# A change to a kernel

A Trainium2 kernel in raw Bass. Each change is traced through the code before it is run; then its result is given, and at the end why.

## The inputs

The reference program's inputs, by name, type and shape:

~~~text
L0_attn_x: float32 [2, 2048, 128]
L0_attn_wq: float32 [128, 128]
L0_attn_bq: float32 [128]
L0_attn_wk: float32 [128, 128]
L0_attn_bk: float32 [128]
L0_attn_wv: float32 [128, 128]
L0_attn_bv: float32 [128]
L0_ffn_router_w: float32 [128, 8]
L0_ffn_router_b: float32 [8]
L0_ffn_expert_w: float32 [8, 128, 128]
L0_ffn_expert_b: float32 [8, 128]
L1_attn_ln1_g: float32 [128]
L1_attn_ln1_b: float32 [128]
L1_attn_ln2_g: float32 [128]
L1_attn_ln2_b: float32 [128]
L1_attn_rms_in_w: float32 [128]
L1_attn_Wq: float32 [128, 128]
L1_attn_Wk: float32 [128, 128]
L1_attn_Wv: float32 [128, 256]
L1_attn_conv_q_w: float32 [128, 4]
L1_attn_conv_k_w: float32 [128, 4]
L1_attn_conv_v_w: float32 [256, 4]
L1_attn_Wa: float32 [128, 4]
L1_attn_dt_bias: float32 [4]
L1_attn_A_log: float32 [4]
L1_attn_Wb: float32 [128, 4]
L1_attn_Wg: float32 [128, 256]
L1_attn_o_norm_w: float32 [64]
L1_attn_Wo: float32 [256, 128]
L1_attn_W2: float32 [128, 128]
L1_attn_b2: float32 [128]
L1_ffn_gate_w: float32 [128, 8]
L1_ffn_gate_b: float32 [8]
L1_ffn_w1: float32 [8, 128, 512]
L1_ffn_b1: float32 [8, 512]
L1_ffn_w2: float32 [8, 512, 128]
L1_ffn_b2: float32 [8, 128]
~~~

## The kernel

This version passes the check below. Parts that the changes do not touch are left out, as marked.

~~~python
import concourse.bass as bass
from concourse import mybir
from contextlib import ExitStack
F32 = mybir.dt.float32
F32R = mybir.dt.float32r
ALU = mybir.AluOpType
ACT = mybir.ActivationFunctionType
AX = mybir.AxisListType
P = 128
B, S, D = 2, 2048, 128
TILES = B * S // P
GT = 4
GROUPS = TILES // GT
GW = GT * P
E = 8
F = 512
FC = F // P
LN_EPS = 1e-5
# ... lines 19 to 55 left out
    def link(self, ins):
        self.eng.wait_ge(self.sem, self.mark(ins))
    def link_alone(self, ins):
        wait_alone(self.eng, self.passed, self.sem, self.mark(ins))
def three_products(pe_nc, out, left, right, start=True, stop=True, skip=False):
    (lh, ll), (rh, rl) = left, right
    for n, (a, b) in enumerate(((lh, rh), (lh, rl), (ll, rh))):
        ins = pe_nc.tensor.matmul(out, a, b, start=(start and n == 0), stop=(stop and n == 2),
# ... lines 64 to 69 stand in the diff
        self.stats, self.mv = sb("stats", [P, TILES, 6]), sb("mean_var", [P, TILES, 2])
        self.veps, self.rstd, self.power = sb("var_eps", [P, TILES]), sb("rstd", [P, TILES]), sb("power", [P, TILES])
        self.xn = sb("xn", [P, 2, GT, D])
        self.power_ready, self.var_ready, self.veps_ready, self.rstd_ready = (
            sem("power_ready"), sem("var_ready"), sem("veps_ready"), sem("rstd_ready"))
        self.xn_ready, self.xt_ready = sem("xn_ready"), sem("xt_ready")
    def rows(self, g):
# ... lines 77 to 99 stand in the diff
            row = lambda ap: ap.rearrange("p o d -> p (o d)")
            ins = self.nc.vector.tensor_scalar(self.xn[:, par, t, :], row(self.X[:, tile, :]),
                                               row(self.mv[:, tile, 0:1]), self.rstd[:, tile],
                                               ALU.subtract, ALU.mult)
        ins.then_inc(self.xn_ready, 1)
    def tensor_transpose(self, pe, g, par):
        pe.wait_ge(self.xn_ready, g + 1)
        for t in range(GT):
            ins = self.nc.tensor.transpose(self.psum[:, self.banks[par], t * P:(t + 1) * P],
# ... lines 109 to 114 stand in the diff
        self.stats, self.mv = sb("stats", [P, TILES, 6]), sb("mean_var", [P, TILES, 2])
        self.veps, self.rstd, self.power = sb("var_eps", [P, TILES]), sb("rstd", [P, TILES]), sb("power", [P, TILES])
        self.xn = sb("xn", [P, 2, GT, D])
        self.power_ready, self.var_ready, self.veps_ready, self.rstd_ready = (
            sem("power_ready"), sem("var_ready"), sem("veps_ready"), sem("rstd_ready"))
        self.xn_ready, self.xt_ready = sem("xn_ready"), sem("xt_ready")
    def rows(self, g):
# ... lines 122 to 144 stand in the diff
            row = lambda ap: ap.rearrange("p o d -> p (o d)")
            ins = self.nc.vector.tensor_scalar(self.xn[:, par, t, :], row(self.X[:, tile, :]),
                                               row(self.mv[:, tile, 0:1]), self.rstd[:, tile],
# ... lines 148 to 154 left out
        ins.then_inc(self.xt_ready, 1)
class Router(WholeFront):
    def __init__(self, ctx, sem, nc, name, X, ident, psum, W, router_w, router_b):
# ... lines 158 to 164 stand in the diff
        self.one, self.two, self.tmp = (sb(n, [P, TILES, E]) for n in ("one", "two", "tmp"))
        self.top, self.tot, self.pick = (sb(n, [P, TILES]) for n in ("top", "total", "pick"))
        self.coef = sb("coef", [P, TILES, E])
        self.coefT = sb("coefT", [P, 2, P])
        self.bdiag = sb("bdiag", [P, TILES // 2 * D])
        self.diag_zero, self.bias_loaded = sem("diag_zero"), sem("bias_loaded")
        self.high_ready, self.xT_ready, self.low_ready = sem("high_ready"), sem("xT_ready"), sem("low_ready")
        self.logits_ready, self.logits_used = sem("logits_ready"), sem("logits_used")
        self.shifted_ready, self.exp_ready, self.coef_ready = sem("shifted_ready"), sem("exp_ready"), sem("coef_ready")
        self.ct_ready, self.coefT_ready, self.bias_ready, self.bias_used = (
            sem("ct_ready"), sem("coefT_ready"), sem("bias_ready"), sem("bias_used"))
    def flat(self, t, g):
        return t[:, bass.ds(g, 1), :].rearrange("p o d -> p (o d)")
    def each(self, ap):
        return ap.unsqueeze(2).to_broadcast([P, TILES, E])
    def vector_front(self, dve, chain):
        nc = self.nc
        def low(g, par):
            dve.wait_ge(self.high_ready, g + 1)
            nc.vector.tensor_tensor(self.flat(self.xl, g), self.psum[:, self.banks[par], :],
                                    self.flat(self.xh, g).bitcast(F32), ALU.subtract).then_inc(self.low_ready, 1)
        def add_bias(g, par):
            dve.wait_ge(self.logits_ready, g + 1)
            nc.vector.tensor_tensor(
                self.lg[:, bass.ts(g, GT), :],
                self.psum[:, self.LOGITS[par], 0:GT * E].rearrange("p (t e) -> p t e", e=E),
                self.router_b.unsqueeze(1).to_broadcast([P, GT, E]), ALU.add).then_inc(self.logits_used, 1)
        self.vector_stats(dve, chain)
        self.vector_normalize(dve, 0, 0, first=True)
        self.vector_normalize(dve, 1, 1, first=True)
# ... lines 195 to 215 left out
    def vector_top1(self, dve, chain):
        v = self.nc.vector
        self.vector_best(chain)
        dve.wait_ge(self.exp_ready, 1)
        chain.link(v.tensor_reduce(self.tot[:], self.ex[:], AX.X, ALU.add))
        chain.link(v.reciprocal(self.top[:], self.tot[:]))
        v.scalar_tensor_tensor(self.coef[:], self.one[:], 0.5, self.each(self.top[:]), ALU.mult, ALU.mult)\
            .then_inc(self.coef_ready, 1)
    def vector_top2(self, dve, chain):
        v, one, two, tmp, ex = self.nc.vector, self.one, self.two, self.tmp, self.ex
        self.vector_best(chain)
        chain.link(v.scalar_tensor_tensor(tmp[:], one[:], -3e38, self.lg[:], ALU.mult, ALU.add))
        chain.link(v.tensor_reduce(self.top[:], tmp[:], AX.X, ALU.max))
        chain.link(v.tensor_tensor(two[:], tmp[:], self.each(self.top[:]), ALU.is_equal))
        self.vector_first(chain, two)
        chain.link(v.tensor_tensor(one[:], one[:], two[:], ALU.add))
        dve.wait_ge(self.exp_ready, 1)
        chain.link(v.tensor_tensor(one[:], one[:], ex[:], ALU.mult))
        chain.link(v.tensor_reduce(self.tot[:], one[:], AX.X, ALU.add))
# ... lines 235 to 247 stand in the diff
    def sync_bias(self, sp, bias):
        sp.wait_ge(self.diag_zero, 1)
        for t in range(TILES // 2):
            sp.dma_start(self.bdiag[t * E:(t + 1) * E, t * D:(t + 1) * D], bias).then_inc(self.bias_loaded, 16)
    def scalar_front(self, act):
        nc = self.nc
        def parts(g, par):
            act.wait_ge(self.xt_ready, g + 1)
            nc.scalar.activation(self.xT[:, par, :], self.psum[:, self.banks[par], :], ACT.Copy)\
                .then_inc(self.xT_ready, 1)
            nc.scalar.activation(self.flat(self.xh, g), self.psum[:, self.banks[par], :], ACT.Copy)\
                .then_inc(self.high_ready, 1)
        with act.Fori(0, GROUPS // 2) as j:
# ... lines 261 to 265 left out
    def scalar_coef_rows(self, act):
        act.wait_ge(self.ct_ready, 1)
        self.nc.scalar.activation(self.coefT[:].rearrange("p a b -> p (a b)"), self.psum[:, self.CT, 0:2 * P], ACT.Copy)\
            .then_inc(self.coefT_ready, 1)
    def tensor_front(self, pe):
        nc = self.nc
        def logits(g, par, first=False):
            pe.wait_ge(self.xT_ready, g + 1)
            if not first:
                pe.wait_ge(self.logits_used, g - 1)
            for t in range(GT):
                tok = slice(t * P, (t + 1) * P)
                ins = nc.tensor.matmul(self.psum[:, self.LOGITS[par], t * E:(t + 1) * E], self.xT[:, par, tok],
# ... lines 279 to 282 left out
        for par in range(2):
            logits(par, par, first=True)
            pe.wait_ge(self.low_ready, par + 1)
            self.tensor_transpose(pe, par + 2, par)
        with pe.Fori(1, GROUPS // 2 - 1) as j:
            for par in range(2):
                logits(j * 2 + par, par)
                pe.wait_ge(self.low_ready, j * 2 + par + 1)
                self.tensor_transpose(pe, j * 2 + par + 2, par)
# ... lines 292 to 298 stand in the diff
            ins = nc.tensor.transpose(self.psum[:, self.CT, n * P:(n + 1) * P],
# ... lines 300 to 313 stand in the diff
        sem = Semaphores(ctx, nc, name)
        ro = Router(ctx, sem, nc, name, X, ident, psum, W, W.rw[:], W.rb[:])
        coef = ro.coef
        sh, sl = sb("staged_high", [P, 2, GW], F32R), sb("staged_low", [P, 2, GW], F32R)
# ... lines 318 to 320 left out
        staged, experts_ready, side_ready, pairs_ready, total_ready, x_ready, added = (
            sem("staged"), sem("experts_ready"), sem("side_ready"), sem("pairs_ready"), sem("total_ready"),
            sem("x_ready"), sem("added"))
# ... lines 324 to 327 left out
        with nc.Block() as block:
            @block.vector
            def _(dve):
                chain = Chain(dve, dve_chain, W.passed)
                def combine(g, n):
                    last = {}
                    for e in range(E // 2):
                        for k in (n, n + 1):
                            if e == 0:
                                dve.wait_ge(experts_ready, g * GT + k + 1)
                            else:
                                dve.wait_ge(dve_chain, last[k])
                            x = ro.flat(X, g * GT + k)
                            ins = nc.vector.scalar_tensor_tensor(x, out(k, e), weight(g * GT + k, e), x,
                                                                 ALU.mult, ALU.add)
                            if e < E // 2 - 1:
                                last[k] = chain.mark(ins)
                            else:
                                ins.then_inc(x_ready, 1)
                def add_side(g, n):
                    for k in (n, n + 1):
                        dve.wait_ge(total_ready, g * GT + k + 1)
                        dve.wait_ge(x_ready, g * GT + k + 1)
                        x = ro.flat(X, g * GT + k)
# ... lines 352 to 358 stand in the diff
                    combine(g, 2)
                    add_side(g, 0)
                    combine(g + 1, 0)
                    add_side(g, 2)
                chain.leave(GROUPS - 1)
# ... lines 364 to 374 stand in the diff
                    if not first or k >= 2:
                        pool.wait_ge(total_ready, t - 1)
                    nc.gpsimd.tensor_tensor(pairs[:, k % 2], side[:, k, 0:2, :], side[:, k, 2:4, :], ALU.add)\
                        .then_inc(pairs_ready, 1)
                    pool.wait_ge(pairs_ready, t + 1)
                    if not first:
                        pool.wait_ge(added, t - 3)
# ... lines 382 to 403 stand in the diff
            def _(sp):
# ... lines 405 to 410 stand in the diff
                    if not first:
                        act.wait_ge(pairs_ready, t - 3)
                    for e in range(E // 2, E):
# ... lines 414 to 425 stand in the diff
            def _(pe):
                def experts(g, par, k, first=False):
                    tok = slice(k * P, (k + 1) * P)
                    if not first:
                        pe.wait_ge(x_ready, g * GT + k - 3)
                        pe.wait_ge(side_ready, (g * GT + k - 3) * (E // 2))
                    for half in range(2):
                        cols = slice(half * 4 * D, (half + 1) * 4 * D)
                        ins = three_products(nc, psum[:, 2 * k + half, :], (sh[:, par, tok], sl[:, par, tok]),
                                             (W.ewh[:, cols], W.ewl[:, cols]))
                    ins.then_inc(experts_ready, 1)
                ro.tensor_front(pe)
# ... lines 438 to 445 stand in the diff
                for k in range(GT):
                    experts(1, 1, k)
                with pe.Fori(1, GROUPS // 2) as j:
                    for par in range(2):
# ... lines 450 to 455 stand in the diff
    QT = S // P
    with ExitStack() as ctx:
        sb = lambda n, s, dt=F32: ctx.enter_context(nc.sbuf_tensor(f"{name}_{n}", s, dt))
# ... lines 459 to 462 left out
        xh, xl, xT = sb("xh", [P, 2, GW], F32R), sb("xl", [P, 2, GW], F32R), sb("xT", [P, 2, GW])
# ... lines 464 to 471 left out
        xT_ready, high_ready, low_ready = sem("xT_ready"), sem("high_ready"), sem("low_ready")
# ... lines 473 to 475 left out
        staged, scores_ready, nbias_ready, exp_ready = (
            sem("staged"), sem("scores_ready"), sem("nbias_ready"), sem("exp_ready"))
        pt_ready, pT_even, pT_odd, out_ready, x_done = (
            sem("pt_ready"), sem("pT_even"), sem("pT_odd"), sem("out_ready"), sem("x_done"))
        with nc.Block() as block:
            @block.vector
            def _(dve):
                chain = Chain(dve, dve_chain, W.passed)
                def low(g, par):
                    dve.wait_ge(high_ready, g + 1)
                    nc.vector.tensor_tensor(xl[:, par, :], psum[:, XB[par], :], xh[:, par, :].bitcast(F32),
                                            ALU.subtract).then_inc(low_ready, 1)
# ... lines 488 to 549 left out
            def _(pool):
                def stage(i, par):
                    cols = bass.ts(i, P)
                    nc.gpsimd.tensor_copy(qsh[:, par, :], qh[:, cols])
                    nc.gpsimd.tensor_copy(qsl[:, par, :], ql[:, cols]).then_inc(staged, 1)
# ... lines 555 to 565 left out
            def _(act):
                def parts(g, par):
                    act.wait_ge(fr.xt_ready, g + 1)
                    nc.scalar.activation(xT[:, par, :], psum[:, XB[par], :], ACT.Copy).then_inc(xT_ready, 1)
                    nc.scalar.activation(xh[:, par, :], psum[:, XB[par], :], ACT.Copy).then_inc(high_ready, 1)
# ... lines 571 to 584 left out
                def even(i, c):
                    act.wait_ge(pt_ready, i * NC + c + 1)
                    nc.scalar.activation(pT[:, c, :], psum[:, TB[c % 2], :], ACT.Copy).then_inc(pT_even, 1)
# ... lines 588 to 609 left out
            def _(pe):
                def project(g, par, first=False):
# ... lines 612 to 620 left out
                    pe.wait_ge(low_ready, g + 1)
# ... lines 622 to 624 left out
                def scores(i, par, b, c, first=False):
                    if c == 0:
                        pe.wait_ge(staged, i + 1)
# ... lines 628 to 678 left out
                for b in range(B):
                    with pe.Fori(b * QT // 2, (b + 1) * QT // 2 - 1) as j:
# ... lines 681 to 684 left out
def second_mixture(nc, name, X, ident, neg_half, psum, W, A):
    with ExitStack() as ctx:
# ... lines 687 to 689 left out
        ro = Router(ctx, sem, nc, name, X, ident, psum, W, W.gw[:], W.gb[:])
        coef, flat = ro.coef, ro.flat
        w1, w2 = sb("w1", [P, E, F]), sb("w2", [P, E, FC * D])
        w1h, w1l = sb("w1h", [P, 2, F], F32R), sb("w1l", [P, 2, F], F32R)
        h = sb("h", [P, 2, FC, GW])
        dve_chain = sem("dve_chain")
        w1_loaded, w2_loaded = sem("w1_loaded"), sem("w2_loaded")
        w_high, w_low = sem("w_high"), sem("w_low")
        up_ready, h_ready, y_ready, y_used = sem("up_ready"), sem("h_ready"), sem("y_ready"), sem("y_used")
        with nc.Block() as block:
            @block.vector
            def _(dve):
# ... lines 702 to 708 stand in the diff
                    for t in range(GT):
                        x = flat(X, g * GT + t)
                        c = coef[:, bass.ds(g * GT + t, 1), bass.ds(e, 1)].rearrange("p o d -> p (o d)")
# ... lines 712 to 723 stand in the diff
                    wait_alone(pool, W.passed, w_high, e + 1)
                    nc.gpsimd.tensor_tensor(w1l[:, par, :], flat(w1, e), w1h[:, par, :].bitcast(F32),
                                            ALU.subtract).then_inc(w_low, 1)
                ro.gpsimd_front(pool)
                with pool.Fori(0, E // 2) as j:
# ... lines 729 to 731 left out
            def _(sp):
                for half in range(2):
                    es = slice(half * E // 2, (half + 1) * E // 2)
                    sp.dma_start(w1[:, es, :], A["L1_ffn_w1"][es].rearrange("e p f -> p e f")).then_inc(w1_loaded, 16)
                for half in range(2):
                    es = slice(half * E // 2, (half + 1) * E // 2)
# ... lines 738 to 740 left out
                ro.sync_bias(sp, A["L1_ffn_b2"])
            @block.scalar
            def _(act):
                def high(e, par):
                    nc.scalar.activation(w1h[:, par, :], flat(w1, e), ACT.Copy).then_inc(w_high, 1)
# ... lines 746 to 756 left out
                def expert(e, par_e, ahead=True):
                    with act.Fori(0, GROUPS // 2) as i:
                        hidden(e, i * 2, 0)
                        hidden(e, i * 2 + 1, 1)
                    if ahead:
                        high(e + 2, par_e)
                with act.Fori(0, E // 2 - 1) as j:
                    expert(j * 2, 0)
                    expert(j * 2 + 1, 1)
                expert(E - 2, 0, ahead=False)
                expert(E - 1, 1, ahead=False)
            @block.tensor
            def _(pe):
                def up(e, g, c, par_e):
                    x = [flat(a, g) for a in (ro.xh, ro.xl)]
                    cols = slice(c * P, (c + 1) * P)
                    three_products(nc, psum[:, HB[c], :], (w1h[:, par_e, cols], w1l[:, par_e, cols]), x)\
                        .then_inc(up_ready, 1)
                def down(e, g, c, par):
                    if c == 0:
                        pe.wait_ge(y_used, e * GROUPS + g + 1)
                    for t in range(GT):
                        tok = slice(t * P, (t + 1) * P)
# ... lines 780 to 782 left out
                    if c == FC - 1:
                        ins.then_inc(y_ready, 1)
                ro.tensor_front(pe)
# ... lines 786 to 793 stand in the diff
                        pe.wait_ge(h_ready, (e * GROUPS + g) * FC + c + 1)
# ... lines 795 to 813 stand in the diff
KEY, VAL = H * KD, H * VD
CONV = 4
RMS_EPS = 1e-6
NQ = TILES * H
def row_stats(nc, eng, chain, stats, mv, src):
    for t in range(GT):
        ins = nc.vector.bn_stats(stats[:, t, :], src[:, t, :])
    chain.link_alone(ins)
    for t in range(GT):
        ins = nc.vector.bn_aggr(mv[:, t, :], stats[:, t, :])
    return ins
def inverse_root(nc, pool, passed, sem, count, out, src, tmp, scale, eps, power):
    nc.gpsimd.tensor_scalar(tmp, src, scale, eps, ALU.mult, ALU.add).then_inc(sem, 1)
    wait_alone(pool, passed, sem, count + 1)
    nc.gpsimd.tensor_tensor(out, tmp, power, ALU.pow).then_inc(sem, 1)
def delta_inputs(nc, X, ident, neg_half, psum, W, M):
    with ExitStack() as ctx:
        sb = lambda n, s, dt=F32: ctx.enter_context(nc.sbuf_tensor(f"in_{n}", s, dt))
        sem = Semaphores(ctx, nc, "in")
        stats, mv = sb("stats", [P, GT, 6]), sb("mv", [P, GT, 2])
# ... lines 834 to 855 left out
        with nc.Block() as block:
            @block.vector
            def _(dve):
                chain = Chain(dve, dve_chain, W.passed)
                dve.wait_ge(wloaded, 16 * M.n_loads)
                with dve.Fori(0, B) as b:
                    chain.turn(b, 1 + (GROUPS // B) * 15)
                    chain.link_alone(nc.vector.memset(cv[:, :, GW:GW + CONV - 1], 0.0))
                    with dve.Fori(0, GROUPS // B) as j:
                        chain.turn(j, 15)
                        g = b * (GROUPS // B) + j
                        x, rows = X[:, bass.ts(g, GT), :], bass.ts(g, GT)
                        row_stats(nc, dve, chain, stats, mv, x).then_inc(mv_ready, 1)
# ... lines 869 to 875 left out
                        row_stats(nc, dve, chain, stats, mv, h0).then_inc(mv_ready, 1)
# ... lines 877 to 882 left out
                        nc.vector.tensor_tensor(y[:], y[:], tiles4(M.ln1b[:]), ALU.add).then_inc(y_ready, 1)
# ... lines 884 to 887 left out
                        nc.vector.tensor_copy(cv[:, :, 0:CONV - 1], cv[:, :, GW:GW + CONV - 1]).then_inc(halo_ready, 1)
# ... lines 889 to 897 left out
                        for c in range(4):
                            dve.wait_ge(th_ready, g * 4 + c + 1)
                            nc.vector.scalar_tensor_tensor(th[:, c, :], th[:, c, :], 1.0, acc[:, c, :],
                                                           ALU.add, ALU.mult).then_inc(s2_ready, 1)
# ... lines 902 to 945 left out
            def _(act):
                act.wait_ge(wloaded, 16 * M.n_loads)
                with act.Fori(0, GROUPS) as g:
# ... lines 949 to 953 left out
                    nc.scalar.activation(hT[:], psum[:, TB, :], ACT.Copy, scale=M.rmsw[:]).then_inc(hT_ready, 1)
                    act.wait_ge(halo_ready, g + 1)
                    for c in range(4):
                        act.wait_ge(proj_ready, g * 4 + c + 1)
                        nc.scalar.activation(cv[:, c, CONV - 1:], psum[:, c, :], ACT.Copy).then_inc(cv_ready, 1)
# ... lines 959 to 1009 left out
def delta_decays(nc, psum, M):
    with ExitStack() as ctx:
# ... lines 1012 to 1019 left out
        flat = lambda t: t[:].rearrange("p t h -> p (t h)")
        def bc(ap):
            return ap.unsqueeze(1).to_broadcast([P, TILES, H])
        with nc.Block() as block:
# ... lines 1024 to 1049 left out
            def _(act):
# ... lines 1051 to 1054 left out
                for n, dst in enumerate((M.gam, M.kap, tot)):
                    act.wait_ge(pe_ready, n + 1)
                    nc.scalar.activation(flat(dst), psum[:, n, 0:NQ], ACT.Exp).then_inc(tot_ready, 1)
# ... lines 1058 to 1066 left out
def delta_scan(nc, ident, psum, M):
    with ExitStack() as ctx:
# ... lines 1069 to 1077 left out
        T, TT, X = sb("T", [P, U, 32]), sb("TT", [P, U, 32]), sb("X", [P, U, 32])
# ... lines 1079 to 1104 left out
        with nc.Block() as block:
# ... lines 1106 to 1141 left out
            def _(act):
                a_ = nc.scalar
                with act.Fori(0, STEPS) as i:
                    a_.activation(ks[:], pair(M.k, i), ACT.Copy)
                    a_.activation(qs[:], pair(M.q, i), ACT.Copy).then_inc(staged, 1)
                    for bb in range(B):
                        act.wait_ge(t4_ready, i * B + bb + 1)
                        a_.activation(T4[:, bb].rearrange("p a b -> p (a b)"), psum[:, bb, :], ACT.Copy).then_inc(T4_ready, 1)
# ... lines 1150 to 1154 left out
                    a_.activation(X2[96:128], bank(XB, 32)[96:128], ACT.Copy).then_inc(X2b_ready, 1)
                    act.wait_ge(y2_ready, i + 1)
                    a_.activation(T64[32:64, :, 0:32], bank(YB, 32)[32:64], ACT.Copy, scale=-1.0).then_inc(T64_ready, 1)
                    a_.activation(TTf[64:96, :, 96:128], bank(2, 32)[64:96], ACT.Copy, scale=-1.0).then_inc(TT2_ready, 1)
                    act.wait_ge(y3_ready, i + 1)
                    a_.activation(TTf[0:64, :, 64:128], bank(0, 64)[0:64], ACT.Copy, scale=-1.0).then_inc(TTf_ready, 1)
                    for bb in range(B):
                        act.wait_ge(uw_ready, i * B + bb + 1)
                        a_.activation(Wn[:, bb * H:(bb + 1) * H, :],
                                      psum[:, 1 + bb, 0:H * (VD + KD)].rearrange("p (u k) -> p u k", k=VD + KD)[:, :, VD:],
                                      ACT.Copy).then_inc(Wn_ready, 1)
                    act.wait_ge(wt_ready, i + 1)
                    a_.activation(WT[:].rearrange("p a b -> p (a b)"), psum[:, 3, 0:B * P], ACT.Copy).then_inc(WT_ready, 1)
                    act.wait_ge(o_ready, i + 1)
                    a_.activation(pair(M.v, i), psum[:, 6, :].rearrange("p (b v) -> p b v", b=B), ACT.Copy).then_inc(o_used, 1)
                    act.wait_ge(S_ready, (i + 1) * 2)
            @block.vector
            def _(dve):
# ... lines 1173 to 1176 left out
                with dve.Fori(0, STEPS) as i:
# ... lines 1178 to 1188 left out
                    dve.wait_ge(x_ready, i * LEVELS + 1)
# ... lines 1190 to 1193 left out
                    for l in range(1, LEVELS):
                        dve.wait_ge(x_ready, i * LEVELS + l + 1)
# ... lines 1196 to 1218 left out
                    for bb in range(B):
                        v.scalar_tensor_tensor(Sd[:, bb, :], Sd[:, bb, :], M.dec[:, bass.ds(bb * STEPS + i, 1)], St[:, bb, :],
                                               ALU.mult, ALU.add).then_inc(S_ready, 1)
                ch.leave(STEPS)
            @block.tensor
            def _(pe):
# ... lines 1225 to 1232 left out
                with pe.Fori(0, STEPS) as i:
                    pe.wait_ge(staged, i + 1)
# ... lines 1235 to 1245 left out
                    for bb in range(B):
                        for h in range(H):
                            rows = slice(32 * h, 32 * h + 32)
# ... lines 1249 to 1253 left out
                    blocks(XB, lambda u, n, blk: Lt[blk, u, blk], lambda u, blk: M.eye32[blk]).then_inc(x_ready, 1)
                    for l in range(1, LEVELS):
                        wait_alone(pe, M.passed, T_ready, i * LEVELS + l)
                        blocks(XB, lambda u, n, blk: Lt[blk, u, blk], lambda u, blk: T[blk, u, :]).then_inc(x_ready, 1)
# ... lines 1258 to 1315 left out
def delta_outputs(nc, X, ident, neg_half, psum, W, M):
    with ExitStack() as ctx:
# ... lines 1318 to 1323 left out
        stats, mv, r2 = sb("stats", [P, GT, 6]), sb("mv", [P, GT, 2]), sb("r2", [P, GT])
# ... lines 1325 to 1333 left out
        with nc.Block() as block:
            @block.vector
            def _(dve):
# ... lines 1337 to 1339 left out
                with dve.Fori(0, GROUPS) as g:
                    ch.turn(g, LINKS)
                    rows = bass.ts(g, GT)
                    dve.wait_ge(sq_ready, g + 1)
                    v.tensor_reduce(ss[:], by_head(sq[:]), AX.X, ALU.add).then_inc(ss_ready, 1)
# ... lines 1345 to 1349 left out
                    v.tensor_tensor(o1[:], o1[:], M.gate[:, rows, :], ALU.mult).then_inc(o1_ready, 1)
# ... lines 1351 to 1358 left out
                    row_stats(nc, dve, ch, stats, mv, x1).then_inc(mv_ready, 1)
# ... lines 1360 to 1364 left out
                    v.tensor_tensor(y[:], y[:], tiles4(M.ln2b[:]), ALU.add).then_inc(y_ready, 1)
# ... lines 1366 to 1385 left out
            def _(act):
                with act.Fori(0, GROUPS) as g:
                    nc.scalar.activation(sq[:], M.v[:, bass.ts(g, GT), :], ACT.Square).then_inc(sq_ready, 1)
                    act.wait_ge(ot_ready, g + 1)
                    nc.scalar.activation(oT[:], psum[:, 0:2, :], ACT.Copy).then_inc(oT_ready, 1)
                    act.wait_ge(ht_ready, g + 1)
                    nc.scalar.activation(hT[:], psum[:, 3, :], ACT.Copy).then_inc(hT_ready, 1)
# ... lines 1393 to 1422 left out
        M.mean, M.rstd = sb("mean", [P, TILES, 1]), sb("rstd", [P, TILES])
# ... lines 1424 to 1434 left out
        M.upto, M.after, M.ones = (consts[:, n * P:(n + 1) * P] for n in range(3))
# ... lines 1436 to 1457 left out
    upto, after, ones = r <= c, r > c, np.ones((P, P))
# ... lines 1459 to 1464 left out
def build(nc, A, out, phases=(0,1,2,3,4,5)):
    ctx = ExitStack()
    with ctx:
        sb = lambda n, s, dt=F32: ctx.enter_context(nc.sbuf_tensor(n, s, dt))
        sem = lambda n: ctx.enter_context(nc.semaphore(n))
        X = sb("X", [P, TILES, D])
        ident = sb("ident", [P, P])
        neg_half = sb("neg_half", [P, GT])
        psum = ctx.enter_context(nc.psum_tensor("psum", [P, 8, 512], F32))
# ... lines 1474 to 1489 left out
        w_high, w_low = sem("w_high"), sem("w_low")
        x_dram = A["L0_attn_x"].rearrange("b (t p) d -> p (b t) d", p=P)
        with nc.sbuf_tensor("ew", [P, E * D], F32) as ew, nc.Block() as block:
# ... lines 1493 to 1518 left out
            def _(act):
                act.wait_ge(w_loaded, 192)
                nc.scalar.activation(W.ewh[:], ew[:], ACT.Copy).then_inc(w_high, 1)
# ... lines 1522 to 1524 left out
                for n, h in enumerate((W.wqh, W.wkh, W.wv)):
                    nc.scalar.activation(h[:], psum[:, 0, n * D:(n + 1) * D], ACT.Copy).then_inc(w_high, 1)
# ... lines 1527 to 1535 left out
            def _(dve):
                dve.wait_ge(w_high, 1)
                nc.vector.tensor_tensor(W.ewl[:], ew[:], W.ewh[:].bitcast(F32), ALU.subtract).then_inc(w_low, 1)
                dve.wait_ge(w_high, 4)
                for n, (h, l) in enumerate(((W.wqh, W.wql), (W.wkh, W.wkl))):
                    nc.vector.tensor_tensor(l[:], psum[:, 0, n * D:(n + 1) * D], h[:].bitcast(F32),
                                            ALU.subtract).then_inc(w_low, 1)
# ... lines 1543 to 1581 left out
~~~

## The check

Each version is built for the chip and then run in the instruction-level simulator with its race detector on. The run must end, and the outputs must be finite and agree with the reference within bounds. A version can fail by a data race, a semaphore race, a deadlock, NaN or inf, wrong values, a read of memory that it has not written, or a refusal by the build. The simulator fills memory that was never written with NaN and refuses most reads of bytes that still belong to an earlier tile.

## Change 1, to the kernel above

~~~diff
--- before.py
+++ after.py
@@ -64,6 +64,7 @@
                                   skip_group_check=skip)
     return ins
 class WholeFront:
+    PARTS = slice(0, 2 * GT), slice(2 * GT, TILES)
     def __init__(self, ctx, sem, nc, name, X, ident, psum, banks, passed):
         self.nc, self.X, self.ident, self.psum, self.banks, self.passed = nc, X, ident, psum, banks, passed
         sb = lambda n, s, dt=F32: ctx.enter_context(nc.sbuf_tensor(f"{name}_{n}", s, dt))
@@ -77,23 +78,29 @@
         return self.X[:, bass.ts(g, GT), :]
     def vector_stats(self, dve, chain):
         nc = self.nc
-        for t in range(TILES):
-            ins = nc.vector.bn_stats(self.stats[:, t, :], self.X[:, t, :])
-        chain.link(ins)
-        for t in range(TILES):
-            ins = nc.vector.bn_aggr(self.mv[:, t, :], self.stats[:, t, :])
-        ins.then_inc(self.var_ready, 1)
-        dve.wait_ge(self.rstd_ready, 1)
+        for part in self.PARTS:
+            for t in range(part.start, part.stop):
+                ins = nc.vector.bn_stats(self.stats[:, t, :], self.X[:, t, :])
+            chain.link(ins)
+            for t in range(part.start, part.stop):
+                ins = nc.vector.bn_aggr(self.mv[:, t, :], self.stats[:, t, :])
+            ins.then_inc(self.var_ready, 1)
     def gpsimd_rstd(self, pool):
         nc = self.nc
         nc.gpsimd.memset(self.power[:], -0.5).then_inc(self.power_ready, 1)
         pool.wait_ge(self.power_ready, 1)
-        pool.wait_ge(self.var_ready, 1)
-        nc.gpsimd.tensor_scalar(self.veps[:], self.mv[:, :, 1], LN_EPS, None, ALU.add).then_inc(self.veps_ready, 1)
-        pool.wait_ge(self.veps_ready, 1)
-        nc.gpsimd.tensor_tensor(self.rstd[:], self.veps[:], self.power[:], ALU.pow).then_inc(self.rstd_ready, 1)
+        for n, part in enumerate(self.PARTS):
+            pool.wait_ge(self.var_ready, n + 1)
+            nc.gpsimd.tensor_scalar(self.veps[:, part], self.mv[:, part, 1], LN_EPS, None, ALU.add)\
+                .then_inc(self.veps_ready, 1)
+            pool.wait_ge(self.veps_ready, n + 1)
+            nc.gpsimd.tensor_tensor(self.rstd[:, part], self.veps[:, part], self.power[:, part], ALU.pow)\
+                .then_inc(self.rstd_ready, 1)
     def vector_normalize(self, dve, g, par, first=False):
-        if not first:
+        if first:
+            dve.wait_ge(self.rstd_ready, 1)
+        else:
+            dve.wait_ge(self.rstd_ready, 2)
             dve.wait_ge(self.xt_ready, g - 1)
         for t in range(GT):
             tile = bass.ds(g * GT + t, 1)
@@ -109,6 +116,7 @@
                                            self.xn[:, par, t, :], self.ident[:])
         ins.then_inc(self.xt_ready, 1)
 class WholeFront:
+    PARTS = slice(0, 2 * GT), slice(2 * GT, TILES)
     def __init__(self, ctx, sem, nc, name, X, ident, psum, banks, passed):
         self.nc, self.X, self.ident, self.psum, self.banks, self.passed = nc, X, ident, psum, banks, passed
         sb = lambda n, s, dt=F32: ctx.enter_context(nc.sbuf_tensor(f"{name}_{n}", s, dt))
@@ -122,23 +130,29 @@
         return self.X[:, bass.ts(g, GT), :]
     def vector_stats(self, dve, chain):
         nc = self.nc
-        for t in range(TILES):
-            ins = nc.vector.bn_stats(self.stats[:, t, :], self.X[:, t, :])
-        chain.link(ins)
-        for t in range(TILES):
-            ins = nc.vector.bn_aggr(self.mv[:, t, :], self.stats[:, t, :])
-        ins.then_inc(self.var_ready, 1)
-        dve.wait_ge(self.rstd_ready, 1)
+        for part in self.PARTS:
+            for t in range(part.start, part.stop):
+                ins = nc.vector.bn_stats(self.stats[:, t, :], self.X[:, t, :])
+            chain.link(ins)
+            for t in range(part.start, part.stop):
+                ins = nc.vector.bn_aggr(self.mv[:, t, :], self.stats[:, t, :])
+            ins.then_inc(self.var_ready, 1)
     def gpsimd_rstd(self, pool):
         nc = self.nc
         nc.gpsimd.memset(self.power[:], -0.5).then_inc(self.power_ready, 1)
         pool.wait_ge(self.power_ready, 1)
-        pool.wait_ge(self.var_ready, 1)
-        nc.gpsimd.tensor_scalar(self.veps[:], self.mv[:, :, 1], LN_EPS, None, ALU.add).then_inc(self.veps_ready, 1)
-        pool.wait_ge(self.veps_ready, 1)
-        nc.gpsimd.tensor_tensor(self.rstd[:], self.veps[:], self.power[:], ALU.pow).then_inc(self.rstd_ready, 1)
+        for n, part in enumerate(self.PARTS):
+            pool.wait_ge(self.var_ready, n + 1)
+            nc.gpsimd.tensor_scalar(self.veps[:, part], self.mv[:, part, 1], LN_EPS, None, ALU.add)\
+                .then_inc(self.veps_ready, 1)
+            pool.wait_ge(self.veps_ready, n + 1)
+            nc.gpsimd.tensor_tensor(self.rstd[:, part], self.veps[:, part], self.power[:, part], ALU.pow)\
+                .then_inc(self.rstd_ready, 1)
     def vector_normalize(self, dve, g, par, first=False):
-        if not first:
+        if first:
+            dve.wait_ge(self.rstd_ready, 1)
+        else:
+            dve.wait_ge(self.rstd_ready, 2)
             dve.wait_ge(self.xt_ready, g - 1)
         for t in range(GT):
             tile = bass.ds(g * GT + t, 1)
@@ -158,7 +172,7 @@
         super().__init__(ctx, sem, nc, name, X, ident, psum, (0, 1), W.passed)
         sb = lambda n, s, dt=F32: ctx.enter_context(nc.sbuf_tensor(f"{name}_{n}", s, dt))
         self.W, self.router_w, self.router_b = W, router_w, router_b
-        self.LOGITS, self.CT = (6, 7), 6
+        self.LOGITS, self.CT, self.BIAS = (6, 7), 6, (6, 7)
         self.xh, self.xl = sb("xh", [P, GROUPS, GW], F32R), sb("xl", [P, GROUPS, GW], F32R)
         self.xT = sb("xT", [P, 2, GW])
         self.lg, self.ex = sb("logits", [P, TILES, E]), sb("exps", [P, TILES, E])
@@ -235,13 +249,11 @@
         chain.link(v.reciprocal(self.top[:], self.tot[:]))
         v.scalar_tensor_tensor(self.coef[:], one[:], 0.5, self.each(self.top[:]), ALU.mult, ALU.mult)\
             .then_inc(self.coef_ready, 1)
-    def vector_bias(self, dve):
-        for g in range(GROUPS):
-            dve.wait_ge(self.bias_ready, g + 1)
-            x = self.rows(g)
-            self.nc.vector.tensor_tensor(x, self.psum[:, 4 + g % 4, :].rearrange("p (t d) -> p t d", d=D), x, ALU.add)\
-                .then_inc(self.bias_used, 1)
-        dve.wait_ge(self.bias_used, GROUPS)
+    def vector_bias(self, dve, g):
+        dve.wait_ge(self.bias_ready, g + 1)
+        x = self.rows(g)
+        self.nc.vector.tensor_tensor(x, self.psum[:, self.BIAS[g % 2], :].rearrange("p (t d) -> p t d", d=D), x,
+                                     ALU.add).then_inc(self.bias_used, 1)
     def gpsimd_front(self, pool):
         self.gpsimd_rstd(pool)
         self.nc.gpsimd.memset(self.bdiag[:], 0.0).then_inc(self.diag_zero, 1)
@@ -292,7 +304,7 @@
         logits(GROUPS - 2, 0)
         logits(GROUPS - 1, 1)
         pe.wait_ge(self.low_ready, GROUPS)
-    def tensor_bias(self, pe):
+    def tensor_coef(self, pe):
         nc = self.nc
         pe.wait_ge(self.coef_ready, 1)
         for n in range(2):
@@ -300,14 +312,15 @@
                                       self.coef[:, n * TILES // 2:(n + 1) * TILES // 2, :]
                                       .rearrange("p t e -> p (t e)"), self.ident[:])
         ins.then_inc(self.ct_ready, 1)
-        pe.wait_ge(self.coefT_ready, 1)
-        pe.wait_ge(self.bias_loaded, TILES // 2 * 16)
-        for g in range(GROUPS):
-            if g >= 4:
-                pe.wait_ge(self.bias_used, g - 3)
-            n, q = g // 4, g % 4
-            nc.tensor.matmul(self.psum[:, 4 + g % 4, :], self.coefT[:, n, :], self.bdiag[:, q * GW:(q + 1) * GW],
-                             start=True, stop=True).then_inc(self.bias_ready, 1)
+    def tensor_bias(self, pe, g):
+        if g == 0:
+            pe.wait_ge(self.coefT_ready, 1)
+            pe.wait_ge(self.bias_loaded, TILES // 2 * 16)
+        if g >= 2:
+            pe.wait_ge(self.bias_used, g - 1)
+        n, q = g // (GROUPS // 2), g % (GROUPS // 2)
+        self.nc.tensor.matmul(self.psum[:, self.BIAS[g % 2], :], self.coefT[:, n, :],
+                              self.bdiag[:, q * GW:(q + 1) * GW], start=True, stop=True).then_inc(self.bias_ready, 1)
 def first_mixture(nc, name, X, ident, psum, W, A):
     with ExitStack() as ctx:
         sb = lambda n, s, dt=F32: ctx.enter_context(nc.sbuf_tensor(f"{name}_{n}", s, dt))
@@ -352,7 +365,6 @@
                         nc.vector.tensor_tensor(x, x, total[:, k, :], ALU.add).then_inc(added, 1)
                 ro.vector_front(dve, chain)
                 ro.vector_top1(dve, chain)
-                ro.vector_bias(dve)
                 combine(0, 0)
                 with dve.Fori(0, GROUPS - 1) as g:
                     chain.turn(g, 4 * (E // 2 - 1))
@@ -364,11 +376,11 @@
                 combine(GROUPS - 1, 2)
                 add_side(GROUPS - 1, 0)
                 add_side(GROUPS - 1, 2)
+                dve.wait_ge(added, TILES)
+                for g in range(GROUPS):
+                    ro.vector_bias(dve, g)
             @block.gpsimd
             def _(pool):
-                def stage(g, par):
-                    nc.gpsimd.tensor_copy(sh[:, par, :], ro.flat(ro.xh, g))
-                    nc.gpsimd.tensor_copy(sl[:, par, :], ro.flat(ro.xl, g)).then_inc(staged, 1)
                 def add_up(g, k, first=False):
                     t = g * GT + k
                     pool.wait_ge(side_ready, (t + 1) * (E // 2))
@@ -382,22 +394,9 @@
                     nc.gpsimd.tensor_tensor(total[:, k, :], pairs[:, k % 2, 0, :], pairs[:, k % 2, 1, :], ALU.add)\
                         .then_inc(total_ready, 1)
                 ro.gpsimd_front(pool)
-                pool.wait_ge(ro.low_ready, 2)
-                stage(0, 0)
-                stage(1, 1)
                 for k in range(GT):
                     add_up(0, k, first=True)
-                stage(2, 0)
-                with pool.Fori(0, GROUPS // 2 - 2) as j:
-                    for par in range(2):
-                        g = j * 2 + par + 1
-                        for k in range(GT):
-                            add_up(g, k)
-                        stage(g + 2, 1 - par)
-                for k in range(GT):
-                    add_up(GROUPS - 3, k)
-                stage(GROUPS - 1, 1)
-                for g in (GROUPS - 2, GROUPS - 1):
+                with pool.Fori(1, GROUPS) as g:
                     for k in range(GT):
                         add_up(g, k)
             @block.sync
@@ -405,6 +404,9 @@
                 ro.sync_bias(sp, A["L0_ffn_expert_b"])
             @block.scalar
             def _(act):
+                def stage(g, par):
+                    nc.scalar.activation(sh[:, par, :], ro.flat(ro.xh, g), ACT.Copy)
+                    nc.scalar.activation(sl[:, par, :], ro.flat(ro.xl, g), ACT.Copy).then_inc(staged, 1)
                 def weigh_side(g, k, first=False):
                     t = g * GT + k
                     act.wait_ge(experts_ready, t + 1)
@@ -414,12 +416,19 @@
                         nc.scalar.activation(side[:, k, e - E // 2, :], out(k, e), ACT.Copy, scale=weight(t, e))\
                             .then_inc(side_ready, 1)
                 ro.scalar_front(act)
+                act.wait_ge(ro.low_ready, 2)
+                stage(0, 0)
+                stage(1, 1)
                 ro.scalar_exp(act)
                 ro.scalar_coef_rows(act)
-                act.wait_ge(ro.coef_ready, 1)
                 for k in range(GT):
                     weigh_side(0, k, first=True)
-                with act.Fori(1, GROUPS) as g:
+                with act.Fori(1, GROUPS // 2) as j:
+                    for par in range(2):
+                        stage(j * 2 + par, par)
+                        for k in range(GT):
+                            weigh_side(j * 2 + par - 1, k, first=False)
+                for g in (GROUPS - 1,):
                     for k in range(GT):
                         weigh_side(g, k)
             @block.tensor
@@ -438,8 +447,8 @@
                 pe.wait_ge(staged, 1)
                 experts(0, 0, 0, first=True)
                 experts(0, 0, 1, first=True)
-                ro.tensor_bias(pe)
-                pe.wait_ge(ro.bias_used, GROUPS)
+                ro.tensor_coef(pe)
+                pe.wait_ge(ro.coefT_ready, 1)
                 experts(0, 0, 2, first=True)
                 experts(0, 0, 3, first=True)
                 pe.wait_ge(staged, 2)
@@ -450,6 +459,10 @@
                         pe.wait_ge(staged, j * 2 + par + 1)
                         for k in range(GT):
                             experts(j * 2 + par, par, k)
+                pe.wait_ge(x_ready, TILES)
+                pe.wait_ge(side_ready, TILES * (E // 2))
+                for g in range(GROUPS):
+                    ro.tensor_bias(pe, g)
 def attention(nc, name, X, ident, neg_half, psum, W):
     SCALE = float(D) ** -0.5
     NC = S // 512
@@ -702,7 +715,6 @@
                 chain = Chain(dve, dve_chain, W.passed)
                 ro.vector_front(dve, chain)
                 ro.vector_top2(dve, chain)
-                ro.vector_bias(dve)
                 dve.sem_inc(y_used, 2)
                 def combine(e, g, par):
                     dve.wait_ge(y_ready, e * GROUPS + g + 1)
@@ -712,12 +724,18 @@
                         ins = nc.vector.scalar_tensor_tensor(x, psum[:, YB[par], t * D:(t + 1) * D], c, x,
                                                              ALU.mult, ALU.add)
                     ins.then_inc(y_used, 1)
-                with dve.Fori(0, E) as e:
+                with dve.Fori(0, E - 1) as e:
                     dve.wait_ge(y_used, e * GROUPS + 2)
                     with dve.Fori(0, GROUPS // 2) as j:
                         combine(e, j * 2, 0)
                         combine(e, j * 2 + 1, 1)
-                dve.wait_ge(y_used, E * GROUPS + 2)
+                dve.wait_ge(y_used, (E - 1) * GROUPS + 2)
+                for g in range(GROUPS):
+                    if g > 0:
+                        combine(E - 1, g - 1, (g - 1) % 2)
+                    ro.vector_bias(dve, g)
+                    dve.wait_ge(ro.bias_used, g + 1)
+                combine(E - 1, GROUPS - 1, 1)
             @block.gpsimd
             def _(pool):
                 def low(e, par):
@@ -786,8 +804,7 @@
                 pe.wait_ge(w_low, 1)
                 for c in range(FC):
                     up(0, 0, c, 0)
-                ro.tensor_bias(pe)
-                pe.wait_ge(ro.bias_used, GROUPS)
+                ro.tensor_coef(pe)
                 pe.wait_ge(w2_loaded, E * 16)
                 def group(e, g, par, ahead):
                     for c in range(FC):
@@ -795,19 +812,20 @@
                         if ahead:
                             up(*ahead[0:2], c, ahead[2])
                         down(e, g, c, par)
-                def expert(e, par_e, last=False):
+                def expert(e, par_e):
                     with pe.Fori(0, GROUPS // 2 - 1) as i:
                         group(e, i * 2, 0, (e, i * 2 + 1, par_e))
                         group(e, i * 2 + 1, 1, (e, i * 2 + 2, par_e))
                     group(e, GROUPS - 2, 0, (e, GROUPS - 1, par_e))
-                    if not last:
-                        pe.wait_ge(w_low, e + 2)
-                    group(e, GROUPS - 1, 1, None if last else (e + 1, 0, 1 - par_e))
+                    pe.wait_ge(w_low, e + 2)
+                    group(e, GROUPS - 1, 1, (e + 1, 0, 1 - par_e))
                 with pe.Fori(0, E // 2 - 1) as j:
                     expert(j * 2, 0)
                     expert(j * 2 + 1, 1)
                 expert(E - 2, 0)
-                expert(E - 1, 1, last=True)
+                for g in range(GROUPS):
+                    ro.tensor_bias(pe, g)
+                    group(E - 1, g, g % 2, (E - 1, g + 1, 1) if g + 1 < GROUPS else None)
 class Holder:
     pass
 H, KD, VD = 4, 32, 64
~~~

### Trace

1. The diff, hunk by hunk.
- `PARTS` plus `vector_stats`, `gpsimd_rstd` and `vector_normalize` (the class is printed twice): statistics run as tiles 0..7, then 8..31. It touches `stats`, `mv`, `veps`, `rstd`, and the semaphores `var_ready`, `veps_ready`, `rstd_ready`.
- Router: `BIAS` = banks 6, 7. `vector_bias` and `tensor_bias` become per-group calls, and `tensor_coef` splits off. It touches `coefT`, `bdiag`, `bias_ready`, `bias_used`.
- first_mixture, Vector: `ro.vector_bias(dve)` goes from before `combine(0, 0)`, and a loop is added after the last `add_side`.
- first_mixture, GpSimd: `stage` goes, and the `add_up` loops merge.
- first_mixture, Scalar: `stage` arrives, and `act.wait_ge(ro.coef_ready, 1)` goes. Loops change; buffers `sh`, `sl`.
- first_mixture, Tensor: `tensor_coef` replaces the bias between experts, and the bias goes last.
- second_mixture: the bias interleaves with expert E-1; banks 6, 7, `y_used`, `bias_used`.

2. Split statistics. GROUPS = 8, TILES = 32. Vector raises `var_ready` to 1 after tile 7's `bn_aggr` and to 2 after tile 31's. GpSimd waits `n + 1` = 1, 2, then `veps_ready` 1, 2, and posts `rstd_ready` 1, 2. Does a normalize read `rstd` or `mv` too early? Groups 0 and 1 use tiles 0..7 and wait for 1; that count comes after `var_ready` 1, so `mv` is covered too. Groups from 2 wait `dve.wait_ge(self.rstd_ready, 2)`. Each count has one posting engine and its increments come in order. The slices cover 0..31 with no gap.

3. `stage` on Scalar. Does `stage(0, 0)` read `xh` and `xl` finished? `act.wait_ge(ro.low_ready, 2)` follows `low(1)`, which waited `high_ready` 2, so groups 0 and 1 are landed. For g = 2..7, Scalar has passed `ct_ready`, posted by Tensor after `pe.wait_ge(self.low_ready, GROUPS)`. Both operands are SBUF, which ScalarE reads and writes.

4. Overwrite of `sh[:, par]`. At j = 1, par = 0, `stage(2, 0)` comes after `weigh_side(0, 0..3)`, which waited `experts_ready` 4, so the matmuls of group 0 are done. Middle: `stage(5, 1)` comes after `weigh_side(3, .)`. Last: `stage(7, 1)` comes after `weigh_side(5, .)`, then `weigh_side(6, .)`, then group 7 by the tail loop. Tensor waits `staged` g + 1 each time. No cycle appears: groups 0 and 1 are staged before `scalar_exp`.

5. The removed `coef_ready` wait on Scalar. Does `weight(t, e)` as scale still follow the writing of `coef`? `scalar_coef_rows` waits `ct_ready`, posted by `tensor_coef` after `pe.wait_ge(self.coef_ready, 1)`. That chain covers Scalar.

6. GpSimd without staging. `add_up(0, k, first=True)` for k = 0..3, then g = 1..7, each k. Its waits on `side_ready`, `total_ready`, `pairs_ready` and `added` keep the same token arithmetic; t runs 0..31 once.

7. The removed `ro.vector_bias(dve)` on Vector. The waits that went with it are `bias_ready` 1..8 and `bias_used` 8. The old bias matmul came after `pe.wait_ge(self.coef_ready, 1)`, so the first of those waits also told Vector that its own write of `coef` had landed. What is left between that write and the first read? `vector_top1` ends with `v.scalar_tensor_tensor(self.coef[:], ...).then_inc(self.coef_ready, 1)`: no `chain.link`, no wait. The next Vector work is `combine(0, 0)`: `dve.wait_ge(experts_ready, 0 * GT + 0 + 1)`, then a `scalar_tensor_tensor` with `weight(0, 0)` as its scalar. The definition of `weight` is left out; Scalar uses `weight(t, e)` as a per-partition scale, and the second mixture's `c = coef[:, ...]` shows the same operand taken from `coef`, which `coef = ro.coef` binds here.

8. Does `experts_ready` 1 imply that `coef` is complete? Tensor runs `pe.wait_ge(staged, 1)`, `experts(0, 0, 0, first=True)`, `experts(0, 0, 1, first=True)`, and only then `ro.tensor_coef(pe)` with its `coef_ready` wait. `staged` 1 comes from Scalar's `stage(0, 0)`, which precedes `scalar_exp`. So counts 1 and 2 hang on `low_ready` and the front only. k = 0 and k = 1 are exactly the two tokens of `combine(0, 0)`. Nothing on the path follows the write of `coef`.

9. Is same-engine order enough? The Trainium skill's VectorE page states that the DRAIN does not make a same-engine read-after-write safe, and that a per-partition scalar operand read directly after its producer, with no semaphore between, was stale in every trial. The kernel agrees: in `vector_top1` the `tensor_reduce` and the `reciprocal` that lead up to the write of `coef` are each a `chain.link`, and `combine` itself waits `dve_chain, last[k]` before rereading `x`. The `experts_ready` wait is on a count that Tensor posts before its `coef_ready` wait, so it orders nothing here. `coef[:, 0, 0]` is written and read by two Vector instructions without an edge. This is an unordered access pair on SBUF, on any schedule.

10. The late bias of the first mixture. Banks 6, 7 last held experts k = 3; Tensor waits `x_ready` 32 and `side_ready` 128 before group 0's bias. For g >= 2 it waits `bias_used` g - 1. Vector waits `added` 32 before touching `x`. `coefT` and `bdiag` are covered by the g == 0 waits. Bank 6 as CT is free before experts k = 3, by `pe.wait_ge(ro.coefT_ready, 1)`.

11. The second mixture. Is `coef` exposed there too? Vector's first `combine` waits `y_ready` 1, and Tensor posts that after `ro.tensor_coef(pe)`, which waited `coef_ready`; it is ordered. Expert 7: `tensor_bias(g)` needs `bias_used` g - 1, and `down` needs `y_used` 57 + g, reached after `combine(7, g - 2)`. Vector's order combine g - 1, bias g meets Tensor's bias g, group g with no cycle. `combine(7, g)` follows `dve.wait_ge(ro.bias_used, g + 1)`, so `x` is ordered. The values of `HB` and `YB` are left out.

12. Weighing. Splits, staging and both late bias loops close on named waits. One fault stands: the first reads of `coef` in `combine(0, 0)` lost the only ordering they had when the bias block left. It needs no unlucky timing for a race detector to report it, and it is met early in the first mixture, before any output comparison. The forecast is a data race on `coef` between Vector's write and Vector's scalar read.

Verdict before the run: it fails with a data race (chance of passing: 7 in 100).

### Result

The version failed with a data race.

~~~text
RaceCondition: Single-core race (core 0)
READ(mix1_coef) without proper synchronization with prior op WRITE(mix1_coef) which is DVE instruction #124, but this READ is only synchronized with DVE instructions through #123.
Prior Instruction I-438 : DVE TensorScalarPtr wait:S[mix1_dve_chain]>=9 out=[dt.float32@mix1_coef_set:[[256, 128], [1, 256]]] in=[dt.float32@mix1_one_set:[[256, 128], [1, 256]], 0.5, dt.float32@mix1_top_set:[[32, 128], [1, 32], [0, 8]]] op0=AluOpType.mult reverse0=False op1=AluOpType.mult reverse1=False apply_transpose=False is_tensor_scalar_addr=False is_scalar_tensor_tensor=True is_tensor_tensor_scan=False negate_second_output=False  update:S[mix1_coef_ready]++1
Current Instruction I-440 : DVE TensorScalarPtr wait:S[mix1_experts_ready]>=1 out=[dt.float32@X_set:[[4096, 128], [1, 128]]] in=[dt.float32@psum_set:[[4096, 128], [1, 128]], dt.float32@mix1_coef_set:[[256, 128], [1, 1]], dt.float32@X_set:[[4096, 128], [1, 128]]] op0=AluOpType.mult reverse0=False op1=AluOpType.add reverse1=False apply_transpose=False is_tensor_scalar_addr=False is_scalar_tensor_tensor=True is_tensor_tensor_scan=False negate_second_output=False  update:S[mix1_dve_chain]++1
~~~

## Trying a fix

Steps 7 to 9 found this. DVE instruction #124 is I-438, writing `mix1_coef` and posting `mix1_coef_ready`; I-440 is the first `combine(0, 0)` read, waiting only `mix1_experts_ready` 1. Vector is synchronized through #123. A wait for `coef_ready` 1 before `combine(0, 0)` supplies the missing order.

~~~diff
--- before.py
+++ after.py
@@ -366,4 +366,5 @@
                 ro.vector_front(dve, chain)
                 ro.vector_top1(dve, chain)
+                dve.wait_ge(ro.coef_ready, 1)
                 combine(0, 0)
                 with dve.Fori(0, GROUPS - 1) as g:
~~~

The single increment of `coef_ready` is posted by the write itself, so count 1 means that `coef` has landed, and every later `combine` follows that wait. The increment depends on nothing after the wait, so no deadlock or count change arises. The remaining risk is a fault hidden behind the first one, chiefly banks 6 and 7 in the second mixture, because `HB` and `YB` are left out. Chance of passing: 88 in 100.

The patched version passed the check.

The run confirms that one added wait removes the race and that no further fault shows in the simulator, including on banks 6 and 7 in the second mixture; the patched version was not run on a chip. The patch cures the fault and gives up no part of the change: Vector only waits for its own write of `coef`. The end of `vector_top1` would serve as well.

## Why change 1 failed

The deciding rule builds on the VectorE page of the Trainium skill: the DRAIN does not make a same-engine read after a write safe, so a Vector read of what Vector wrote needs a wait that covers the write, or an explicit drain, between the two. Before the change `dve.wait_ge(self.bias_ready, g + 1)` protected the read. The page measured stale `[P, 1]` scalars on trn2 after a `tensor_reduce`; here a `scalar_tensor_tensor` produces them, so wrong coefficients on a chip are possible, though no run on a chip is shown here.

The trace in hindsight. The forecast before the run was right. Steps 7 to 9 decided it, and they hold.

The recounts hold: 32 tiles, 8 groups, `side_ready` 128, `y_used` 57 + g, and `stage(5, 1)` after `weigh_side(3, .)`. The trace named no second fault, and the patched version showed none.

Step 7 took the operand of `weight` from its uses, since its definition is left out; the message confirms `mix1_coef` as a one-column input. Step 11 left `HB` and `YB` open. The failing run does not settle that; the patched version leaves those lines alone and met no simulator fault there.

To carry over. When a block is moved away from between a Vector write and a Vector read of the same buffer, list the waits it carried and check whether any remaining wait implies that the write completed; a count does not imply it when its increment is not ordered after that write's completion, either directly or through waits on other engines.
